# A change to a kernel

A Trainium2 kernel in Tile for eight cores. Each change is traced through the code before it is run; then its result is given, and at the end why.

## The inputs

From the reference program:

~~~python
kernel_name = 'mk_xattn_ffn_d1_seqx_r4_fa5268'
~~~

The reference program's inputs, by name, type and shape, before any split over the cores:

~~~text
x: bfloat16 [16, 512, 256]
ctx_768: bfloat16 [16, 1601, 192]
L0_xattn_Wq: bfloat16 [256, 256]
L0_xattn_Wk: bfloat16 [192, 256]
L0_xattn_Wv: bfloat16 [192, 256]
L0_xattn_Wo: bfloat16 [256, 256]
L0_xattn_bo: bfloat16 [256]
L0_ffn_w_gate: bfloat16 [704, 256]
L0_ffn_w_up: bfloat16 [704, 256]
L0_ffn_w_down: bfloat16 [256, 704]
~~~

## The kernel

This version passes the check below.

~~~python
from concourse import mybir
import concourse.bass as bass
from concourse.masks import make_identity
A = mybir.AluOpType
AF = mybir.ActivationFunctionType
AX = mybir.AxisListType
F32 = mybir.dt.float32
BF = mybir.dt.bfloat16
I32 = mybir.dt.int32
PSUM = bass.MemoryType.PSUM
B = 2
N = 512
M = 1601
NCH = 13
MT = 65
D = 256
C = 192
FF = 704
def input_shard_spec():
    core = ("core_a", "core_b", "hbm")
    return {"x": (core, None, None), "ctx_768": (core, None, None)}
def elems(ap):
    n = 1
    for s in ap.shape[1:]:
        n *= s
    return n
class Meter:
    def __init__(self, eng, cost, key, rate):
        self.eng, self.cost, self.key, self.rate = eng, cost, key, rate
    def __getattr__(self, name):
        fn = getattr(self.eng, name)
        def call(*args, **kw):
            out = kw.get("out", args[0] if args else None)
            aps = [a for a in (out, kw.get("in_"), kw.get("in0"), kw.get("in1")) if hasattr(a, "shape")]
            self.cost[self.key] += self.rate(name, out, aps)
            return fn(*args, **kw)
        return call
def dve_rate(name, out, aps):
    n = max(elems(a) for a in aps)
    bf = all(a.dtype == BF for a in aps)
    if name == "reciprocal":
        r = 8.3
    elif name in ("tensor_copy", "tensor_scalar", "memset"):
        r = 0.3 if bf else 0.6
    elif name == "tensor_tensor":
        r = 0.55 if bf else 1.04
    else:
        r = 1.04
    return 0.09 + n * r * 1e-3
def pool_rate(name, out, aps):
    return 0.1 + max(elems(a) for a in aps) * 2.1e-3
def pe_rate(name, out, aps):
    return elems(out)
class Kern:
    def __init__(self, tc, ins, outs):
        self.tc, self.nc, self.ins, self.out = tc, tc.nc, ins, outs[0]
        self.cost = dict(dve=0.0, pool=0.0, pe=0, m=0)
        self.V = Meter(tc.nc.vector, self.cost, "dve", dve_rate)
        self.G = Meter(tc.nc.gpsimd, self.cost, "pool", pool_rate)
        self.T = Meter(tc.nc.tensor, self.cost, "pe", pe_rate)
    def quant(self, src, P, F, dst, pre, pool, sfx=""):
        w, V, G = self.work, self.V, self.G
        nb = F // 16
        blk = lambda ap: ap.rearrange("p (b k) -> p b k", k=16)
        bc = lambda ap: ap.unsqueeze(2).to_broadcast([P, nb, 16])
        am = w.tile([P, nb], F32, name="q_am", tag="q_am" + sfx, bufs=1 if sfx else 2)
        sc = w.tile([P, nb], F32, name="q_sc", tag="q_sc" + sfx, bufs=1 if sfx else 2)
        r = w.tile([P, nb], F32, name="q_r", tag="q_r" + sfx, bufs=1 if sfx else 2)
        v = w.tile([P, F], F32, name="q_v", tag="q_v" + sfx, bufs=1 if sfx else 2)
        e = w.tile([P, F], I32, name="q_e", tag="q_e" + sfx, bufs=1)
        m = w.tile([P, F], BF, name="q_m", tag="q_m" + sfx, bufs=1 if sfx else 2)
        t = w.tile([P, F], BF, name="q_t", tag="q_t" + sfx, bufs=1 if sfx else 2)
        q = w.tile([P, F], BF, name="q_q", tag="q_q" + sfx, bufs=1 if sfx else 2)
        V.tensor_reduce(out=am[:], in_=blk(src), axis=AX.X, op=A.max, apply_absolute_value=True)
        V.tensor_scalar(out=sc[:], in0=am[:], scalar1=pre / 6.0, scalar2=1e-12, op0=A.mult, op1=A.max)
        V.reciprocal(out=r[:], in_=sc[:])
        V.tensor_scalar(out=r[:], in0=r[:], scalar1=pre * (1.0 - 2.0 ** -20), scalar2=None, op0=A.mult)
        (G if pool > 0 else V).tensor_tensor(out=blk(v[:]), in0=blk(src), in1=bc(r[:]), op=A.mult)
        yield "np"
        V.tensor_scalar(out=e[:], in0=v[:].bitcast(I32), scalar1=0x7F800000, scalar2=None, op0=A.bitwise_and)
        V.tensor_scalar(out=m[:], in0=e[:].bitcast(F32), scalar1=1.0, scalar2=96.0, op0=A.max, op1=A.mult)
        (G if pool > 1 or pool < 0 else V).tensor_tensor(out=t[:], in0=v[:], in1=m[:], op=A.add)
        yield "np"
        V.tensor_tensor(out=q[:], in0=t[:], in1=m[:], op=A.subtract)
        (G if pool > 2 else V).tensor_tensor(out=blk(dst), in0=blk(q[:]), in1=bc(sc[:]), op=A.mult)
    def consts(self):
        nc, k = self.nc, self.keep
        self.ident_b = k.tile([128, 128], BF, name="ident_b")
        self.ident_f = k.tile([128, 128], F32, name="ident_f")
        self.mhalf = k.tile([128, 4], F32, name="mhalf")
        self.wz = k.tile([128, 512], BF, name="wz")
        nc.vector.memset(self.wz[:], 0.0)
        make_identity(nc, self.ident_b[:])
        nc.gpsimd.memset(self.mhalf[:], -0.5)
    def load(self):
        nc, k, ins = self.nc, self.keep, self.ins
        self.xs, self.cs = [], []
        for b in range(B):
            self.xs.append(k.tile([128, 4, D], BF, name=f"xs{b}"))
            self.cs.append(k.tile([128, NCH, C], BF, name=f"cs{b}"))
        self.wq_r = k.tile([128, 2, D], BF, name="wq_r")
        self.wk_r = k.tile([128, 2, D], BF, name="wk_r")
        self.wv = k.tile([128, 2, D], BF, name="wv")
        self.wo = k.tile([128, 2, D], BF, name="wo")
        self.bo = k.tile([128, D], BF, name="bo")
        def ld_x(b, eng):
            eng.dma_start(out=self.xs[b][:], in_=ins["x"][b].rearrange("(t p) d -> p t d", p=128))
        def ld_c(b, eng, eng2):
            src = ins["ctx_768"][b][0:1536].rearrange("(p c) k -> p c k", c=12)
            for i, e in ((0, eng), (1, eng2)):
                e.dma_start(out=self.cs[b][:, 6 * i:6 * i + 6, :], in_=src[:, 6 * i:6 * i + 6, :])
            eng2.dma_start(out=self.cs[b][0:MT, 12, :], in_=ins["ctx_768"][b][1536:M])
        ld_x(0, nc.sync)
        ld_c(0, nc.scalar, nc.sync)
        nc.scalar.dma_start(out=self.wk_r[:, 0, :], in_=ins["L0_xattn_Wk"][0:128])
        nc.scalar.dma_start(out=self.wk_r[64:128, 1, :], in_=ins["L0_xattn_Wk"][128:C])
        nc.sync.dma_start(out=self.wq_r[:], in_=ins["L0_xattn_Wq"][:, :].rearrange("(k p) e -> p k e", p=128))
        nc.scalar.dma_start(out=self.wv[:, 0, :], in_=ins["L0_xattn_Wv"][0:128])
        nc.scalar.dma_start(out=self.wv[64:128, 1, :], in_=ins["L0_xattn_Wv"][128:C])
        ld_x(1, nc.sync)
        ld_c(1, nc.sync, nc.sync)
        nc.sync.dma_start(out=self.wo[:], in_=ins["L0_xattn_Wo"][:, :].rearrange("(k p) e -> p k e", p=128))
        nc.sync.dma_start(out=self.bo[:], in_=ins["L0_xattn_bo"][:].unsqueeze(0).to_broadcast([128, D]))
        self.wg_r = k.tile([128, 6, D], BF, name="wg_r")
        self.wu_r = k.tile([128, 6, D], BF, name="wu_r")
        self.wd_r = k.tile([128, 2, FF], BF, name="wd_r")
        for t, nm in ((self.wg_r, "L0_ffn_w_gate"), (self.wu_r, "L0_ffn_w_up")):
            nc.sync.dma_start(out=t[:, 0:5, :], in_=ins[nm][0:640].rearrange("(i p) k -> p i k", p=128))
            nc.sync.dma_start(out=t[0:64, 5, :], in_=ins[nm][640:FF])
        nc.sync.dma_start(out=self.wd_r[:], in_=ins["L0_ffn_w_down"][:, :].rearrange("(i p) k -> p i k", p=128))
    def pads(self):
        nc, k = self.nc, self.keep
        self.wq = k.tile([128, 2, 8, 32], BF, name="wq")
        self.wk = k.tile([128, 2, 8, 32], BF, name="wk")
        self.va = [k.tile([128, NCH, 16, 17], BF, name=f"va{b}") for b in range(B)]
        nc.vector.memset(self.wk[:], 0.0)
        nc.vector.memset(self.wq[:], 0.0)
        nc.vector.memset(self.wk_r[0:64, 1, :], 0.0)
        nc.vector.memset(self.wv[0:64, 1, :], 0.0)
        nc.vector.memset(self.kT[0][:, 0:2, 1600:NCH * 128], 0.0)
        nc.gpsimd.memset(self.va[0][:, :, :, 16:17], 1.0)
        nc.gpsimd.tensor_copy(out=self.wk[:, 0, :, 0:16], in_=self.wk_r[:, 0, 0:128].rearrange("p (h d) -> p h d", d=16))
        nc.gpsimd.tensor_copy(out=self.wk[64:128, 1, :, 0:16], in_=self.wk_r[64:128, 1, 0:128].rearrange("p (h d) -> p h d", d=16))
    def late_pads(self):
        nc = self.nc
        for i in range(2):
            nc.vector.tensor_scalar(out=self.wq[:, i, :, 0:16], in0=self.wq_r[:, i, 0:128].rearrange("p (h d) -> p h d", d=16),
                                    scalar1=0.25, scalar2=None, op0=A.mult)
    def ln(self, src, P, T, dst, tag):
        nc, w = self.nc, self.work
        st = w.tile([128, 4, 6], F32, name="ln_st" + tag, tag="ln_st" + tag)
        mv = w.tile([128, 4, 2], F32, name="ln_mv" + tag, tag="ln_mv" + tag)[:, 0:T]
        rs = w.tile([128, 4], F32, name="ln_rs" + tag, tag="ln_rs" + tag)[:, 0:T]
        for t in range(T):
            self.V.bn_stats(out=st[:, t, :], in_=src(t))
        for t in range(T):
            self.V.bn_aggr(out=mv[:, t, :], in_=st[:, t, :])
        self.V.tensor_scalar(out=rs, in0=mv[:, :, 1], scalar1=1e-5, scalar2=None, op0=A.add)
        self.G.tensor_tensor(out=rs, in0=rs, in1=self.mhalf[:, 0:T], op=A.pow)
        yield "np"
        for t in range(T):
            self.V.tensor_scalar(out=dst(t), in0=src(t), scalar1=mv[:, t, 0:1], scalar2=rs[:, t:t + 1],
                                    op0=A.subtract, op1=A.mult)
    def evict(self, out, in_):
        self.ev += 1
        if self.ev % 2 and self.startup:
            self.nc.scalar.copy(out=out, in_=in_)
        else:
            self.V.tensor_copy(out=out, in_=in_)
    def ps_m(self, shape, dt):
        self.cost["m"] += 1
        return self.psm_cur.tile(shape, dt, name="pm", tag="m")
    def ctx_T(self, b):
        nc, k = self.nc, self.keep
        cT0, cT1 = self.cT[b] = (self.work.tile([128, M], BF, name="cT0", tag="cT0", bufs=1),
                                 self.work.tile([128, M], BF, name="cT1", tag="cT1", bufs=1))
        for part, (dst, w0, pw) in enumerate(((cT0, 0, 128), (cT1, 64, 128))):
            for c0 in range(0, NCH, 8):
                ps = self.ps_m([128, 1024], BF)
                tot = 0
                for c in range(c0, min(NCH, c0 + 8)):
                    mm = 128 if c < 12 else MT
                    self.T.transpose(ps[0:pw, (c - c0) * 128:(c - c0) * 128 + mm], self.cs[b][0:mm, c, w0:w0 + pw],
                                        self.ident_b[0:mm, 0:mm])
                    tot += mm
                self.evict(dst[0:pw, c0 * 128:c0 * 128 + tot], ps[0:pw, 0:tot])
                yield "go"
        yield
    def x_T(self, b, t0, nt):
        w = self.work
        xn = w.tile([128, 4, D], BF, name="xn", tag="xn", bufs=1)[:, 0:nt, :]
        if b not in self.xT:
            self.xT[b] = w.tile([128, 2, N], BF, name="xT", tag="xT", bufs=1)
        yield from self.ln(lambda t: self.xs[b][:, t0 + t, :], 128, nt, lambda t: xn[:, t, :], "1")
        yield
        ps = self.ps_m([128, 1024], BF)
        for kk in range(2):
            for t in range(nt):
                self.T.transpose(ps[:, (kk * nt + t) * 128:(kk * nt + t + 1) * 128], xn[:, t, kk * 128:(kk + 1) * 128], self.ident_b[:])
        self.evict(self.xT[b][:, :, t0 * 128:(t0 + nt) * 128], ps[:, 0:256 * nt].rearrange("p (k n) -> p k n", k=2))
        yield
    def k01(self, m0):
        mw = min(512, M - m0)
        for g in range(2):
            ps = self.ps_m([128, 512], F32)
            for i in range(2):
                self.T.matmul(ps[:, 0:mw], lhsT=self.wk[:, i, 4 * g:4 * g + 4, :], rhs=self.cT[0][i][:, m0:m0 + mw], start=i == 0, stop=i == 1)
            self.evict(self.kT[0][:, g, m0:m0 + mw], ps[:, 0:mw])
            self.ready.add(("k", 0, g, m0 // 512))
            yield "go"
    def q01(self, n0):
        ps = self.ps_m([128, 512], F32)
        for g in range(2):
            for kk in range(2):
                self.T.matmul(ps[:, g * 256:(g + 1) * 256], lhsT=self.wq[:, kk, 4 * g:4 * g + 4, :], rhs=self.xT[0][:, kk, n0:n0 + 256],
                              start=kk == 0, stop=kk == 1)
        for g in range(2):
            if n0 == 0:
                self.qT[0][g] = self.keep.tile([128, N], BF, name=f"qT0{g}")
            self.evict(self.qT[0][g][:, n0:n0 + 256], ps[:, g * 256:(g + 1) * 256])
            self.ready.add(("q", 0, g, n0 // 256))
        yield "go"
    def qk2(self, b, hf):
        nc, k, w = self.nc, self.keep, self.work
        cT, xT = self.cT[b], self.xT[b]
        kst = w.tile([128, M], BF, name="kst", tag="kst", bufs=1)
        qst = w.tile([128, N], BF, name="qst", tag="qst", bufs=1)
        for g in (2 * hf, 2 * hf + 1):
            self.G.memset(self.kT[b][:, g, :], 0.0)
            qt = self.qT[b][g] = k.tile([128, N], BF, name=f"qT{b}{g}")
            self.G.memset(qt[:], 0.0)
        ps = self.ps_m([128, N], F32)
        for kk in range(2):
            self.T.matmul(ps[:], lhsT=self.wq_r[:, kk, 128 * hf:128 * hf + 128], rhs=xT[:, kk, :], start=kk == 0, stop=kk == 1)
        self.V.tensor_scalar(out=qst[:], in0=ps[:], scalar1=0.25, scalar2=None, op0=A.mult)
        for g in (2 * hf, 2 * hf + 1):
            qt = self.qT[b][g]
            for j in range(4):
                r = 64 * (g % 2) + 16 * j
                nc.sync.dma_start(out=qt[32 * j:32 * j + 16, :], in_=qst[r:r + 16, :])
        yield "go"
        for m0, mw in ((0, 512), (512, 512), (1024, 512), (1536, MT)):
            ps = self.ps_m([128, 512], F32)
            for i in range(2):
                self.T.matmul(ps[:, 0:mw], lhsT=self.wk_r[:, i, 128 * hf:128 * hf + 128], rhs=cT[i][:, m0:m0 + mw], start=i == 0, stop=i == 1)
            self.evict(kst[:, m0:m0 + mw], ps[:, 0:mw])
            if m0 < 1536:
                yield "go"
        for g in (2 * hf, 2 * hf + 1):
            for j in range(4):
                r = 64 * (g % 2) + 16 * j
                nc.sync.dma_start(out=self.kT[b][32 * j:32 * j + 16, g, 0:M], in_=kst[r:r + 16, :])
            self.ready.update([("q", b, g, 0), ("q", b, g, 1)] + [("k", b, g, i) for i in range(4)])
        yield "go"
    def vproj(self, b, c1=0):
        nc = self.nc
        cT0, cT1 = self.cT[b]
        for c0 in range(c1, NCH, 2):
            nc2 = min(2, NCH - c0)
            ps = self.ps_m([128, 512], F32)
            for c in range(c0, c0 + nc2):
                mm = 128 if c < 12 else MT
                o = (c - c0) * D
                self.T.matmul(ps[0:mm, o:o + D], lhsT=cT0[:, c * 128:c * 128 + mm], rhs=self.wv[:, 0, :], start=True, stop=False)
                self.T.matmul(ps[0:mm, o:o + D], lhsT=cT1[:, c * 128:c * 128 + mm], rhs=self.wv[:, 1, :], start=False, stop=True)
            mm = 128 if c0 < 12 else MT
            self.evict(self.va[b][0:mm, c0:c0 + nc2, :, 0:16].rearrange("p c h d -> p (c h) d"),
                       ps[0:mm, 0:D * nc2].rearrange("p (h d) -> p h d", d=16))
            self.ready.update(("v", b, c) for c in range(c0, c0 + nc2))
            yield "go"
    def phase(self, b, n0, W):
        per = 512 // W
        for sg in range(4 // per):
            pairs = [(sg * per + gl, c) for c in range(NCH) for gl in range(per)]
            for i in range(NCH):
                for j in range(4):
                    yield dict(b=b, n0=n0, W=W, j=j, pairs=pairs[i * per:(i + 1) * per], first=i == 0, last=i == NCH - 1, sg=sg)
    def scores(self, un, u, warm=0):
        nc = self.nc
        nb = 3 - u % 2
        s = self.pss.tile([128, 512 * nb], F32, name=f"s{nb}", tag=f"s{nb}")
        W = un[0]["W"]
        for _ in range(warm):
            nc.tensor.matmul(s[:, 0:512], lhsT=self.wz[:, 0:128], rhs=self.wz[:], start=True, stop=True)
        for q in range(512 // W):
            for i, bk in enumerate(un):
                r = slice(32 * bk["j"], 32 * bk["j"] + 32)
                g, c = bk["pairs"][q]
                nc.tensor.matmul(s[:, i * 512 + q * W:i * 512 + (q + 1) * W], lhsT=self.kT[bk["b"]][r, g, c * 128:c * 128 + 128],
                                 rhs=self.qT[bk["b"]][g][r, bk["n0"]:bk["n0"] + W], start=True, stop=True)
        return s
    def exp(self, un, s):
        p = self.pp.tile([128, 1536], BF, name="p", tag="p")
        self.nc.scalar.activation(out=p[:, 0:512 * len(un)], in_=s[:, 0:512 * len(un)], func=AF.Exp)
        return p
    def av4(self, grp):
        nc = self.nc
        W = grp[0][0]["W"]
        per = 512 // W
        for q in range(per):
            for bk, p, i in grp:
                j, b = bk["j"], bk["b"]
                g, c = bk["pairs"][q]
                mm = 128 if c < 12 else MT
                gl = g % per
                nc.tensor.matmul(self.o[32 * j:32 * j + 17, gl * W:(gl + 1) * W], lhsT=self.va[b][0:mm, c, 4 * g + j, :],
                                 rhs=p[0:mm, i * 512 + q * W:i * 512 + (q + 1) * W], start=bk["first"] and q == 0, stop=c == NCH - 1,
                                 skip_group_check=True)
        bk = grp[-1][0]
        if bk["last"]:
            self.norm_a(bk)
            return bk
    def norm_a(self, bk):
        bk["os"] = os = self.work.tile([128, 512], F32, name="os", tag="os", bufs=1)
        self.nc.vector.tensor_copy(out=os[:], in_=self.o[:])
    def norm_b(self, bk):
        nc, w, os = self.nc, self.work, bk["os"]
        b, W, sg = bk["b"], bk["W"], bk["sg"]
        ps = self.ps_m([128, 512], F32)
        for t in range(4):
            nc.tensor.transpose(ps[:, t * 128:(t + 1) * 128], os[:, t * 128:(t + 1) * 128], self.ident_f[:])
        v = ps[:].rearrange("p (t h e) -> p t h e", t=4, h=4)
        rc = w.tile([128, 4, 4], F32, name="rc", tag="rc")
        nc.vector.reciprocal(out=rc[:], in_=v[:, :, :, 16])
        nt = W // 128
        per = 512 // W
        for gl in range(per):
            g = sg * per + gl
            t0 = bk["n0"] // 128
            for tl in range(nt):
                i = gl * nt + tl
                nc.vector.tensor_tensor(out=self.on[b][:, t0 + tl, 64 * g:64 * g + 64].rearrange("p (h d) -> p h d", d=16),
                                        in0=v[:, i, :, 0:16], in1=rc[:, i, :].unsqueeze(2).to_broadcast([128, 4, 16]), op=A.mult)
        yield
    def w_quant(self, k):
        src = (self.wg_r, self.wu_r)[k]
        for i0, ni, P in ((0, 2, 128), (2, 2, 128), (4, 1, 128), (5, 1, 64)):
            ap = src[0:P, i0:i0 + ni, :].rearrange("p i k -> p (i k)")
            yield from self.quant(ap, P, ni * D, ap, 1.0, 3)
            yield "np"
        ap = self.wd_r[:, k, :]
        yield from self.quant(ap, 128, FF, ap, 1.0, 3)
        yield "np"
        self.wq_left -= 1
    def w_T(self):
        nc, k = self.nc, self.keep
        self.wgT = k.tile([128, 2, FF], BF, name="wgT")
        self.wuT = k.tile([128, 2, FF], BF, name="wuT")
        self.wdT = k.tile([128, 6, D], BF, name="wdT")
        self.G.memset(self.wdT[64:128, 5, :], 0.0)
        while self.wq_left:
            yield "wait"
        for src, dst in ((self.wg_r, self.wgT), (self.wu_r, self.wuT)):
            for kk in range(2):
                ps = self.ps_m([128, 1024], BF)
                for i in range(6):
                    P = 128 if i < 5 else 64
                    self.T.transpose(ps[:, i * 128:i * 128 + P], src[0:P, i, kk * 128:(kk + 1) * 128], self.ident_b[0:P, 0:P])
                self.V.tensor_copy(out=dst[:, kk, :], in_=ps[:, 0:FF])
                yield "go"
        for c0, nch in ((0, 4), (4, 2)):
            ps = self.ps_m([128, 1024], BF)
            for c in range(c0, c0 + nch):
                P = 128 if c < 5 else 64
                for i in range(2):
                    self.T.transpose(ps[0:P, (c - c0) * 256 + i * 128:(c - c0) * 256 + i * 128 + 128],
                                        self.wd_r[:, i, c * 128:c * 128 + P], self.ident_b[:])
            nf = 4 if c0 == 0 else 1
            self.V.tensor_copy(out=self.wdT[:, c0:c0 + nf, :].rearrange("p c d -> p (c d)"), in_=ps[:, 0:256 * nf])
            if c0:
                self.V.tensor_copy(out=self.wdT[0:64, 5, :], in_=ps[0:64, 256:512])
            yield "go"
        yield
        self.wt_done = True
    def ffn(self, b, t0, nt):
        w, V, G, T = self.work, self.V, self.G, self.T
        flat = lambda ap: ap.rearrange("p t d -> p (t d)")
        psb = self.ps_m([128, 1024], BF)
        for i in range(nt):
            for kk in range(2):
                T.transpose(psb[:, i * 256 + kk * 128:i * 256 + (kk + 1) * 128], self.on[b][:, t0 + i, kk * 128:(kk + 1) * 128], self.ident_b[:])
        oT = w.tile([128, 4, 128], BF, name="oT", tag="oT")[:, 0:2 * nt, :]
        V.tensor_copy(out=flat(oT), in_=psb[:, 0:256 * nt])
        xb = w.tile([128, 2, D], F32, name="xb", tag="xb")[:, 0:nt, :]
        G.tensor_tensor(out=xb, in0=self.xs[b][:, t0:t0 + nt, :], in1=self.bo[:].unsqueeze(1).to_broadcast([128, nt, D]), op=A.add)
        yield
        ps = self.ps_m([128, 512], F32)
        for i in range(nt):
            for kk in range(2):
                T.matmul(ps[:, i * D:(i + 1) * D], lhsT=oT[:, 2 * i + kk, :], rhs=self.wo[:, kk, :], start=kk == 0, stop=kk == 1)
        x1 = w.tile([128, 2, D], F32, name="x1", tag="x1")[:, 0:nt, :]
        V.tensor_tensor(out=flat(x1), in0=ps[:, 0:D * nt], in1=flat(xb), op=A.add)
        h0 = w.tile([128, 2, D], F32, name="h0", tag="h0")[:, 0:nt, :]
        yield from self.ln(lambda i: x1[:, i, :], 128, nt, lambda i: h0[:, i, :], "2")
        hq = w.tile([128, 2, D], BF, name="hq", tag="hq")[:, 0:nt, :]
        yield from self.quant(flat(h0), 128, nt * D, flat(hq), 1.0, 0, "f")
        yield
        psb = self.ps_m([128, 1024], BF)
        for i in range(nt):
            for kk in range(2):
                T.transpose(psb[:, i * 256 + kk * 128:i * 256 + (kk + 1) * 128], hq[:, i, kk * 128:(kk + 1) * 128], self.ident_b[:])
        hT = w.tile([128, 4, 128], BF, name="hT", tag="hT")[:, 0:2 * nt, :]
        V.tensor_copy(out=flat(hT), in_=psb[:, 0:256 * nt])
        yield
        gT = w.tile([128, 2, 6, 128], BF, name="gT", tag="gT")[:, 0:nt]
        left = [nt]
        self.put(*[self.glu(b, t0, nt, i, hT, gT, x1, left) for i in range(nt)])
    def glu(self, b, t0, nt, i, hT, gT, x1, left):
        w, V, G, T = self.work, self.V, self.G, self.T
        flat = lambda ap: ap.rearrange("p t d -> p (t d)")
        while not self.wt_done:
            yield "wait"
        h2 = w.tile([128, FF], F32, name="h2", tag="h2")
        for f0 in range(0, FF, 256):
            fw = min(256, FF - f0)
            ps = self.ps_m([128, 512], F32)
            for o0, wT in ((0, self.wgT), (256, self.wuT)):
                for kk in range(2):
                    T.matmul(ps[:, o0:o0 + fw], lhsT=hT[:, 2 * i + kk, :], rhs=wT[:, kk, f0:f0 + fw], start=kk == 0, stop=kk == 1)
            yield "hold"
            th = w.tile([128, 256], F32, name="th", tag="th")
            self.nc.scalar.activation(out=th[:, 0:fw], in_=ps[:, 0:fw], func=AF.Tanh, scale=0.5)
            w1 = w.tile([128, 256], F32, name="w1", tag="w1")
            V.scalar_tensor_tensor(out=w1[:, 0:fw], in0=th[:, 0:fw], scalar=1.0, in1=ps[:, 0:fw], op0=A.add, op1=A.mult)
            V.tensor_tensor(out=h2[:, f0:f0 + fw], in0=w1[:, 0:fw], in1=ps[:, 256:256 + fw], op=A.mult)
            yield "go" if f0 + 256 < FF else "np"
        gq = w.tile([128, 768], BF, name="gq", tag="gq")
        G.memset(gq[:, FF:768], 0.0)
        yield from self.quant(h2[:], 128, FF, gq[:, 0:FF], 0.5, 0 if self.tail else 2)
        yield
        psb = self.ps_m([128, 1024], BF)
        for c in range(6):
            T.transpose(psb[:, c * 128:(c + 1) * 128], gq[:, c * 128:(c + 1) * 128], self.ident_b[:])
        V.tensor_copy(out=gT[:, i].rearrange("p i n -> p (i n)"), in_=psb[:, 0:768])
        left[0] -= 1
        if left[0]:
            return
        yield
        ps = self.ps_m([128, 512], F32)
        for i in range(nt):
            for c in range(6):
                T.matmul(ps[:, i * D:(i + 1) * D], lhsT=gT[:, i, c, :], rhs=self.wdT[:, c, :], start=c == 0, stop=c == 5)
        V.tensor_tensor(out=flat(self.mine[b][:, t0:t0 + nt, :]), in0=ps[:, 0:D * nt], in1=flat(x1), op=A.add)
        self.ready.update((b, t) for t in range(t0, t0 + nt))
        yield
    def gather(self, b, t0, nt):
        nc, tc = self.nc, self.tc
        mine, every = self.mine[b][:, t0:t0 + nt, :], self.every.tile([128, 8, nt * D], BF, name="every", tag="every")
        with tc.collective(replica_groups=[list(range(8))], shared_outs=[every[:]], sems=1) as cc:
            (recv,) = cc.sems
            cc.remote_dma_broadcast_einops(every[:], mine.rearrange("p t d -> p (t d)"), remote_sem=recv, repeat="R p f -> S p R f")
            cc.wait_inc(recv, 16, acquire=[every[:]])
        ov = self.out[:, :, :].rearrange("(r b) (t p) d -> b p r t d", b=B, p=128)[b]
        ev = every[:].rearrange("p r (t d) -> p r t d", t=nt)
        for r in range(8):
            nc.sync.dma_start(out=ov[:, r, t0:t0 + nt], in_=ev[:, r])
    def drain(self, gen):
        for _ in gen:
            pass
    def main(self):
        nc = self.nc
        stream = []
        for b, n0, W in ((0, 0, 256), (0, 256, 256), (1, 0, 256), (1, 256, 128), (1, 384, 128)):
            stream += list(self.phase(b, n0, W))
        units = []
        while stream:
            nb = 2 if len(units) % 2 else 3
            while any(a["W"] != stream[0]["W"] for a in stream[:nb]):
                nb -= 1
            units.append(stream[:nb])
            stream = stream[nb:]
        class Job:
            def __init__(self, gen):
                self.gen, self.ready, self.name = gen, 0.0, gen.__name__
                self.np = gen.__name__ == "w_quant"
        def chain(*gens):
            for g in gens:
                yield from g
        queue, active, held = [], [], []
        clk = dict(now=0.0, dve=0.0, pool=0.0, mi=0, cols=0)
        mfree = [0.0, 0.0]
        cost = self.cost
        def put(*gens):
            queue.extend(Job(g) for g in gens)
        self.put = put
        def advance(job):
            cost.update(dve=0.0, pool=0.0, pe=0, m=0)
            try:
                r = next(job.gen)
            except StopIteration:
                r = "end"
            t = clk["now"]
            if cost["dve"]:
                t = clk["dve"] = max(t, clk["dve"]) + cost["dve"]
            if cost["pool"]:
                t = clk["pool"] = max(t, clk["pool"]) + cost["pool"]
            job.np = r == "np"
            job.ready = t + (0.6 if cost["dve"] or cost["pool"] else 0.0) - (0.8 if job.np else 0.0)
            for _ in range(cost["m"]):
                mfree[clk["mi"] % len(mfree)] = job.ready
                clk["mi"] += 1
            clk["cols"] += cost["pe"]
            return r
        def step(limit, only_np=False):
            for job in list(queue):
                n = sum(j.name == job.name for j in active)
                if job.name == "ffn" and (n or self.wq_left) or job.name == "glu" and n > 1:
                    continue
                queue.remove(job)
                active.append(job)
            for job in list(active):
                if job in held or job.ready > clk["now"]:
                    continue
                if not job.np and (only_np or mfree[clk["mi"] % len(mfree)] > clk["now"]):
                    continue
                if clk["dve"] > clk["now"] + limit:
                    return False
                active.remove(job)
                r = advance(job)
                if r == "hold":
                    held.append(job)
                    job.mi = (clk["mi"] - 1) % len(mfree)
                    mfree[job.mi] = 1e9
                if r == "go":
                    job.ready = 0.0
                if r != "end":
                    active.append(job)
                if r != "wait":
                    return True
            return False
        def post():
            for job in list(held):
                held.remove(job)
                advance(job)
                clk["now"] += 0.27
                mfree[job.mi] = job.ready
        def need(un, av):
            for bk in un:
                for g, c in bk["pairs"]:
                    keys = [("v", bk["b"], c)] if av else [("q", bk["b"], g, bk["n0"] // 256), ("k", bk["b"], g, c // 4)]
                    while any(k not in self.ready for k in keys):
                        late.append(clk["now"])
                        advance(first)
        def scores(u, warm=0):
            need(units[u], False)
            return self.scores(units[u], u, warm)
        late = []
        def ones():
            self.G.memset(self.va[1][:, :, :, 16:17], 1.0)
            self.G.tensor_copy(out=self.ident_f[:], in_=self.ident_b[:])
            yield "go"
        put(chain(self.k01(512), self.v0, self.k01(1024), self.k01(1536), ones(), self.x_T(0, 2, 2), self.qk2(0, 1), self.q01(256),
                  self.x_T(1, 0, 4), self.ctx_T(1), self.qk2(1, 0), self.qk2(1, 1), self.vproj(1)))
        first = queue[0]
        put(self.w_quant(0), self.w_quant(1), self.w_T())
        nu = len(units)
        ss = {0: scores(0), 1: scores(1)}
        ps = {}
        norms = []
        pend = []
        def av():
            while len(pend) >= 4:
                grp = pend[:4]
                del pend[:4]
                need([x[0] for x in grp], True)
                done = self.av4(grp)
                if done is not None:
                    clk["dve"] = max(clk["dve"], clk["now"]) + 0.6
                    norms.append(done)
                    return
        def norm(end=False):
            if not norms or not end and norms[0]["n0"] + norms[0]["W"] == N and norms[0]["b"] == 1:
                return False
            done = norms.pop()
            self.drain(self.norm_b(done))
            clk["dve"] = max(clk["dve"], clk["now"]) + 1.5
            mfree[clk["mi"] % len(mfree)] = clk["dve"]
            clk["mi"] += 1
            clk["cols"] += 512
            t0, nt = done["n0"] // 128, done["W"] // 128
            if done["sg"] == nt - 1:
                put(self.ffn(done["b"], t0, nt))
                if nt == 2 or end:
                    put(self.gath_gen(done["b"], 0 if t0 == 0 else 2, 2))
            return True
        def exp(u):
            clk["now"] += 0.1 + 0.45 * len(units[u])
            p = self.exp(units[u], ss.pop(u))
            pend.extend((bk, p, i) for i, bk in enumerate(units[u]))
        for u in range(0, nu, 2):
            exp(u)
            if u + 2 < nu:
                ss[u + 2] = scores(u + 2)
            av()
            post()
            near = any(bk["last"] for x in units[u + 1:u + 4] for bk in x)
            if u % 10 == 0: print("S", u, {k: round(v, 1) for k, v in clk.items()}, [round(x, 1) for x in mfree], [(j.gen.__name__, round(j.ready, 1)) for j in active], len(held), len(queue))
            if first in active and not near:
                step(1.2)
            while step(0.0 if near else 1.2, True):
                pass
            if u + 1 < nu:
                exp(u + 1)
            if u + 3 < nu:
                ss[u + 3] = scores(u + 3, warm=min(2, max(0, -(-(1350 - clk["cols"]) // 512))))
            clk["cols"] = 0
            norm()
            while clk["cols"] < 1300 and step(0.0 if near else 1.2):
                pass
            while step(0.0 if near else 1.2, True):
                pass
        while pend:
            norm()
            av()
        def finish():
            self.tail = True
            mfree[:] = [clk["now"]] * 5
            clk["mi"] = 0
            norm(True)
            while active or queue:
                clk["now"] += 0.2
                post()
                while step(1.0):
                    pass
            print('late', len(late), late[:5], late[-5:], 'now', clk['now'])
        return finish
    def gath_gen(self, b, t0, nt):
        while any((b, t) not in self.ready for t in range(t0, t0 + nt)):
            yield "wait"
        self.gather(b, t0, nt)
        yield
    def run(self):
        tc = self.tc
        with (
            tc.tile_pool(name="keep", bufs=1) as self.keep,
            tc.tile_pool(name="work", bufs=2) as self.work,
            tc.tile_pool(name="pp", bufs=5) as self.pp,
            tc.tile_pool(name="every", bufs=2) as self.every,
            tc.tile_pool(name="pso", bufs=1, space=PSUM) as self.pso,
            tc.tile_pool(name="psm", bufs=2, space=PSUM) as self.psm,
        ):
            k = self.keep
            self.ev = 0
            self.ready = set()
            self.wt_done = False
            self.wq_left = 2
            self.qT, self.cT, self.xT = [{}, {}], {}, {}
            self.kT = [k.tile([128, 4, NCH * 128], BF, name=f"kT{b}") for b in range(B)]
            self.mine = [k.tile([128, 4, D], BF, name=f"mine{b}") for b in range(B)]
            self.on = [k.tile([128, 4, D], BF, name=f"on{b}") for b in range(B)]
            self.o = self.pso.tile([128, 512], F32, name="o")
            self.startup = True
            self.tail = False
            E = mybir.EngineType
            with tc.manual_schedule(engines={E.PE, E.Activation, E.DVE, E.Pool}):
                self.load()
                self.consts()
                with tc.tile_pool(name="pst", bufs=5, space=PSUM) as self.psm_cur:
                    for _ in range(13):
                        ps = self.ps_m([128, 512], F32)
                        self.nc.tensor.matmul(ps[:], lhsT=self.wz[:, 0:128], rhs=self.wz[:], start=True, stop=True)
                    self.pads()
                    self.nc.vector.memset(self.o[:], 0.0)
                    xt = self.x_T(0, 0, 2)
                    next(xt)
                    self.late_pads()
                    ct = self.ctx_T(0)
                    for _ in range(4):
                        next(ct)
                    next(xt)
                    self.drain(ct)
                    self.drain(self.k01(0))
                    self.drain(xt)
                    self.drain(self.q01(0))
                    self.v0 = self.vproj(0)
                    next(self.v0)
                self.startup = False
                self.psm_cur = self.psm
                with tc.tile_pool(name="pss", bufs=1, space=PSUM, reuse_waits="tile") as self.pss:
                    finish = self.main()
                with tc.tile_pool(name="pst2", bufs=5, space=PSUM, reuse_waits="tile") as self.psm_cur:
                    finish()
def kernel(tc, ins, outs):
    Kern(tc, ins, outs).run()
~~~

## The check

Each version is built for the chip and then run in the instruction-level simulator with its race detector on. The run must end, and the outputs must be finite and agree with the reference within bounds. A version can fail by a data race, a semaphore race, a deadlock, NaN or inf, wrong values, a read of memory that it has not written, or a refusal by the build. The simulator fills memory that was never written with NaN and refuses most reads of bytes that still belong to an earlier tile. Tile gives a tile its slot at its first write; tiles of one tag take their slots in the order in which the code first writes them, while other ready work may be reordered; a deadlock over slots is found when the kernel is built. The race detector takes semaphore waits and drains, with what follows from them, as order. Queue order serves between TensorE's matmuls and transposes, except in the row-tile case below; on another engine it does not order a compute instruction's write after an earlier compute instruction's read, whatever the distance. It also counts as data races, when nothing orders them, two engines on one PSUM bank and 32-partition quadrant, reads included; two matmuls from different row tiles of one tiling mode into one bank and quadrant; and two Pool instructions in which different Q7 cores both read or both write the same 16 partitions, the cores being counted from each operand's start partition. A wait on an engine's compute instruction covers its earlier compute instructions. Most reads of SBUF or PSUM bytes last written under another tensor's name are refused, padding included.

## Change 1, to the kernel above

~~~diff
--- before.py
+++ after.py
@@ -226,9 +226,12 @@
         kst = w.tile([128, M], BF, name="kst", tag="kst", bufs=1)
         qst = w.tile([128, N], BF, name="qst", tag="qst", bufs=1)
         for g in (2 * hf, 2 * hf + 1):
+            if g in self.qT[b]:
+                continue
             self.G.memset(self.kT[b][:, g, :], 0.0)
             qt = self.qT[b][g] = k.tile([128, N], BF, name=f"qT{b}{g}")
             self.G.memset(qt[:], 0.0)
+        yield "go"
         ps = self.ps_m([128, N], F32)
         for kk in range(2):
             self.T.matmul(ps[:], lhsT=self.wq_r[:, kk, 128 * hf:128 * hf + 128], rhs=xT[:, kk, :], start=kk == 0, stop=kk == 1)
@@ -442,6 +445,7 @@
                 T.matmul(ps[:, i * D:(i + 1) * D], lhsT=gT[:, i, c, :], rhs=self.wdT[:, c, :], start=c == 0, stop=c == 5)
         V.tensor_tensor(out=flat(self.mine[b][:, t0:t0 + nt, :]), in0=ps[:, 0:D * nt], in1=flat(x1), op=A.add)
         self.ready.update((b, t) for t in range(t0, t0 + nt))
+        self.groups -= 1
         yield
     def gather(self, b, t0, nt):
         nc, tc = self.nc, self.tc
@@ -504,17 +508,20 @@
         def step(limit, only_np=False):
             for job in list(queue):
                 n = sum(j.name == job.name for j in active)
-                if job.name == "ffn" and (n or self.wq_left) or job.name == "glu" and n > 1:
+                if job.name == "w_quant" and clk["now"] < 20:
+                    continue
+                if job.name == "ffn" and (n or self.wq_left or self.groups > 1) or job.name == "glu" and n > 1:
                     continue
                 queue.remove(job)
                 active.append(job)
+                self.groups += job.name == "ffn"
             for job in list(active):
                 if job in held or job.ready > clk["now"]:
                     continue
                 if not job.np and (only_np or mfree[clk["mi"] % len(mfree)] > clk["now"]):
                     continue
-                if clk["dve"] > clk["now"] + limit:
-                    return False
+                if clk["dve"] > clk["now"] + (limit if job is first or first not in active else limit - 0.6):
+                    continue
                 active.remove(job)
                 r = advance(job)
                 if r == "hold":
@@ -524,7 +531,7 @@
                 if r == "go":
                     job.ready = 0.0
                 if r != "end":
-                    active.append(job)
+                    active.insert(0 if job is first else len(active), job)
                 if r != "wait":
                     return True
             return False
@@ -549,7 +556,19 @@
             self.G.memset(self.va[1][:, :, :, 16:17], 1.0)
             self.G.tensor_copy(out=self.ident_f[:], in_=self.ident_b[:])
             yield "go"
-        put(chain(self.k01(512), self.v0, self.k01(1024), self.k01(1536), ones(), self.x_T(0, 2, 2), self.qk2(0, 1), self.q01(256),
+        def vs(n):
+            for _ in range(n):
+                next(self.v0)
+                yield "go"
+        def setup():
+            for g in (2, 3):
+                self.G.memset(self.kT[0][:, g, :], 0.0)
+                self.qT[0][g] = self.keep.tile([128, N], BF, name=f"qT0{g}")
+                self.G.memset(self.qT[0][g][:], 0.0)
+            self.G.memset(self.va[1][:, :, :, 16:17], 1.0)
+            self.G.tensor_copy(out=self.ident_f[:], in_=self.ident_b[:])
+        setup()
+        put(chain(self.k01(512), vs(2), self.k01(1024), self.x_T(0, 2, 2), vs(1), self.qk2(0, 1), vs(1), self.k01(1536), self.v0, self.q01(256),
                   self.x_T(1, 0, 4), self.ctx_T(1), self.qk2(1, 0), self.qk2(1, 1), self.vproj(1)))
         first = queue[0]
         put(self.w_quant(0), self.w_quant(1), self.w_T())
@@ -644,6 +663,7 @@
             self.ready = set()
             self.wt_done = False
             self.wq_left = 2
+            self.groups = 0
             self.qT, self.cT, self.xT = [{}, {}], {}, {}
             self.kT = [k.tile([128, 4, NCH * 128], BF, name=f"kT{b}") for b in range(B)]
             self.mine = [k.tile([128, 4, D], BF, name=f"mine{b}") for b in range(B)]
~~~

### Trace

1. Hunks in order.
 - `qk2`: skips allocation and memsets for a `g` already in `self.qT[b]`; adds a `yield "go"` before the first `ps_m`. Touches kT[b], qT{b}{g}, tags kst and qst.
 - `glu`: `self.groups -= 1` after the last write of `mine`.
 - `step`: holds `w_quant` until `clk["now"]` is 20; gates `ffn` on `groups > 1`; counts groups; uses a lower DVE limit for jobs other than `first`; `continue` replaces `return False`; `first` is reinserted at index 0.
 - `main`: adds `vs` and `setup`, reorders the chain, drops `ones()` from it.
 - `run`: `self.groups = 0`.

2. The shared generator `self.v0`. `vproj` takes c0 = 0, 2, 4, 6, 8, 10, 12, so it has seven yields. Startup consumes c0=0. `vs(2)` takes 2 and 4, the next `vs(1)` takes 6, the second 8, and `self.v0` in the chain finishes 10 and 12. Could `next(self.v0)` raise StopIteration inside `vs`? Five of seven yields are used by the last `vs`, so no. All 13 chunks of va[0] get values.

3. Lifetime of cT[0] and xT[0], both bufs=1. Readers of cT[0] are k01, v0 and qk2(0,1). All stand before `self.ctx_T(1)`, which first writes the next cT0/cT1. Readers of xT[0] after startup are qk2(0,1) and q01(256); `x_T(0, 2, 2)` fills columns 256:512 before both, and `x_T(1, 0, 4)` follows both. qk2(0,1) reads `xT[:, kk, :]` over all 512 columns: 0:256 from startup and 256:512 from the new earlier x_T. No unwritten read, and no slot wanted before its last reader is issued.

4. Key readiness. Scores of chunk 12 need ("k",0,g,3), now produced after qk2(0,1). `need` loops `advance(first)` until the key appears. In phase (0,0), sg=0, c=12 sits at blocks 48 to 51; sg=1 starts at block 52 and wants g 2 and 3, whose keys come from qk2(0,1). Each key is added in the same segment that emits the producing copy or DMA, or in a later one. q01(256) supplies ("q",0,0..1,1) before the n0=256 scores or `need` forces it. The order of the chain therefore changes time only, not data.

5. Who writes qT02 and qT03 now? `setup()` allocates them from `self.keep` with the names that qk2 used, and memsets each fully. qk2(0,1) sees 2 and 3 in `self.qT[0]` and continues; its later loop reads `qt = self.qT[b][g]`, the same tile. The DMAs write partitions 32j to 32j+15 over those zeros. kT[0] g=2,3 is zeroed on 0:1664 by setup, then columns 0:M are filled by DMA; columns 1601:1664 remain zero. For b=1, `self.qT[1]` is empty at hf=0 and holds only 0 and 1 at hf=1, so both memset pairs run. Tile orders the Pool memset before the DMA. SBUF gains no tile.

6. Pool instructions in setup: memsets, the ones column of va[1], and `tensor_copy` from ident_b to ident_f. Each operand is SBUF starting at partition 0, legal for GpSimd. The copy reads partitions of its own core. The ones column and vproj(1)'s columns 0:16 are disjoint. Removing `ones()` leaves neither write missing: ident_f is written before the first `norm_b`.

7. The new yield in qk2. kst and qst are only named before it and get no slot until written. Before the yield no PSUM tile is open. `first` is a single job, so no second qk2 can interleave. With b=0, the yield merely spends a step.

8. PSUM tag "m", two slots in the main phase. A glu at "hold" has matmuls issued whose Tanh and DVE readers come later in program order. If the other slot were held in the same way and one more "m" tile were issued meanwhile, PE would wait on a slot whose reader stands behind a later DVE eviction: a cycle. Does `continue` open that? The `mfree` test stays before it, and a hold sets `mfree[job.mi] = 1e9`, so non-np jobs stop when the rotation reaches a held slot. np segments take none: the glu's "np" leads into quant, and ln's into `tensor_scalar`.

9. Bypasses of that test are `norm` and `need`. Before `norm`, `post()` empties `held`; the single `step(1.2)` can then hold one glu, since `first` may not be ready. norm_b takes the other slot and the pointer rests on the held one, which blocks further issue. Closed for norm. `need` could advance `first` past held slots if the chain were late while glus run. Phases of b=0 hold 208 blocks, about 42 pairs, roughly 100 on the model clock. The chain has about 53 segments and one or two run per pair, now with `first` at index 0 and a 0.6 advantage in the limit. glus need phase (0,0), about 50, plus both w_quants and w_T. The chain should finish before b=1 is asked for. Not provable exactly by hand, but the change moves away from lateness.

10. Early `need` calls, when the chain may be behind, occur before any glu exists, so nothing is held. Each forced segment evicts its own tile before the next opens.

11. w_quant delayed to 20: Pool work is about 2240 × 3 × 2.1e-3 = 14 per k, so both end near 50 to 60. w_T yields "wait" until `wq_left` is 0, and ffn and glu wait likewise. Quant tags without suffix have two slots; users are the two w_quants, then at most two glus, because `n > 1` blocks a third and glus wait for `wt_done`. q_e, with one slot, is written and read in one segment.

12. `groups`. It rises once per admitted ffn and falls once per group, after `left[0]` reaches 0. Groups are (0,0), (0,2), (1,0), (1,2), (1,3). A third ffn waits until one of two ends; glus need no further ffn, so they drain. x1 has two slots and is read until the final add, just before the decrement, so at most two x1 tiles are open. gather waits on `ready` keys set in that same segment. The gate cannot lock.

13. Termination. `step` returns True only after an advance that is not "wait". In `finish`, `now` grows by 0.2 per trip, so limits and the 20 threshold pass. If `need` exhausted `first`, a later step gets "end" and drops it. `first` is bound before any `step` call. All eight cores build the same trace, so gathers agree in order.

14. Weighing. Data, names and slots close. The riskiest new access is qk2(0,1)'s matmul over all of xT and cT at its earlier place, closed by `self.x_T(0, 2, 2)` standing before it and `self.ctx_T(1)` after it. The residual risk is a slot cycle from shifted job timing, met only if `need` is late while a glu is held; the new priority of `first` makes that unlikely. The forecast is a pass.

Verdict before the run: it passes the check (chance of passing: 82 in 100).

### Result

The version passed the check.

## Why change 1 passed

A near version deadlocked:

~~~text
concourse.bass_interp.DeadlockException: Deadlock detected!
Tile x1_3839 (needed by I-3840, InstTensorTensor from kernel.py::36) is waiting for a slot of tag 'x1' (without tag= or offset=, a tile's tag is its name) of pool 'work' (bufs=2); all of that tag's slots are held by x1_2357, x1_3111.
Tile pm_4059 (needed by I-4060, InstMatmult from kernel.py::36) is waiting for a slot of tag 'm' of pool 'psm' (bufs=2); all of that tag's slots are held by pm_3836, pm_3849.
If the tiles on a line above must be live at the same time, raise bufs= for their tag or give some of them another tag.
[cut]
~~~

From that version to this one:

~~~diff
--- before.py
+++ after.py
@@ -232,4 +232,5 @@
             qt = self.qT[b][g] = k.tile([128, N], BF, name=f"qT{b}{g}")
             self.G.memset(qt[:], 0.0)
+        yield "go"
         ps = self.ps_m([128, N], F32)
         for kk in range(2):
@@ -445,4 +446,5 @@
         V.tensor_tensor(out=flat(self.mine[b][:, t0:t0 + nt, :]), in0=ps[:, 0:D * nt], in1=flat(x1), op=A.add)
         self.ready.update((b, t) for t in range(t0, t0 + nt))
+        self.groups -= 1
         yield
     def gather(self, b, t0, nt):
@@ -509,8 +511,9 @@
                 if job.name == "w_quant" and clk["now"] < 20:
                     continue
-                if job.name == "ffn" and (n or self.wq_left) or job.name == "glu" and n > 1:
+                if job.name == "ffn" and (n or self.wq_left or self.groups > 1) or job.name == "glu" and n > 1:
                     continue
                 queue.remove(job)
                 active.append(job)
+                self.groups += job.name == "ffn"
             for job in list(active):
                 if job in held or job.ready > clk["now"]:
@@ -661,4 +664,5 @@
             self.wt_done = False
             self.wq_left = 2
+            self.groups = 0
             self.qT, self.cT, self.xT = [{}, {}], {}, {}
             self.kT = [k.tile([128, 4, NCH * 128], BF, name=f"kT{b}") for b in range(B)]
~~~

The easiest place to break is `x1`, allocated with tag "x1" in `work` (bufs=2). It is written in `ffn` and last read by `V.tensor_tensor(out=flat(self.mine...), ..., in1=flat(x1), ...)` at the end of the group's last `glu`. An `ffn` job ends once it has put its glus, so `n` alone admits a new one while older groups still hold their x1.

The near version did that: x1_3839 found both slots held by x1_2357 and x1_3111. Likely pm_3836 feeds that blocked add, `in0=ps[:, 0:D * nt]`, and so keeps one of the two "m" slots. I-4060, a matmul, then waited for an "m" slot. Likely the older groups could not reach the adds that free their x1. The message names the tiles but prints no readers.

In this version `self.groups > 1` keeps an ffn out, `self.groups += job.name == "ffn"` counts its admission, and `self.groups -= 1` stands after the group's final read of x1. At most two groups are open, which equals bufs=2, so a third x1 write is always emitted after the last read of an older one. The deciding rule, from the setup and the message, is that a slot must be freed by work that does not itself wait behind the tile asking for it. The new `yield "go"` in `qk2` also differs; no run isolates it.

On a chip. No chip run of this version is shown, and a pass in the simulator leaves that open.

The trace in hindsight. Step 12 decided it: "at most two x1 tiles are open" is the bound that the near version lacked. It did not tie x1 to the "m" slots, which the near version's message also names.

Step 9 miscounts "about 53 segments". The chain yields 2+2+2+3+1+6+1+2+2+1 = 22 times up to `self.q01(256)`, then 3+5+6+6+7 = 27, in all 49. The smaller number only strengthens its argument.

The pass shows that this schedule builds without a slot cycle; whether `need` ever advanced `first` past a held slot, step 9's open doubt, is not printed. Steps 9 and 14 rested on an estimate of the schedule, called "Not provable exactly by hand".

To carry over. When a change reshuffles a job scheduler, count how many jobs can hold each multi-slot tag from first write to last read, including follow-up jobs that outlive the one that wrote it. Check that the admission gate is no wider than `bufs`, and that its decrement stands after the last read.
